# A change to a kernel

A Trainium2 kernel in raw Bass. Each change is traced through the code before it is run; then its result is given, and at the end why.

## The inputs

From the reference program:

~~~python
kernel_name = 'mk_gnn_resnorm_d1_gnn_r16_6e1e0a'
~~~

The reference program's inputs, by name, type and shape:

~~~text
x: float32 [3125, 128]
src: int32 [103125]
dst: int32 [103125]
L0_gnn_Wq1: float32 [128, 512]
L0_gnn_bq1: float32 [512]
L0_gnn_Wk1: float32 [128, 512]
L0_gnn_bk1: float32 [512]
L0_gnn_Wv1: float32 [128, 512]
L0_gnn_bv1: float32 [512]
L0_gnn_Ws1: float32 [128, 512]
L0_gnn_bs1: float32 [512]
L0_gnn_Wq2: float32 [512, 256]
L0_gnn_bq2: float32 [256]
L0_gnn_Wk2: float32 [512, 256]
L0_gnn_bk2: float32 [256]
L0_gnn_Wv2: float32 [512, 256]
L0_gnn_bv2: float32 [256]
L0_gnn_Ws2: float32 [512, 128]
L0_gnn_bs2: float32 [128]
~~~

## The kernel

This version passes the check below. Parts that the changes do not touch are left out, as marked.

~~~python
from contextlib import ExitStack
import concourse.bass as bass
import concourse.mybir as mybir
F32 = mybir.dt.float32
F16 = mybir.dt.float16
BF16 = mybir.dt.bfloat16
I32 = mybir.dt.int32
ALU = mybir.AluOpType
ACT = mybir.ActivationFunctionType
AX = mybir.AxisListType
RMAX = bass.bass_isa.ReduceOp.max
N = 3125
TP = 125
NT = N // TP
C = 128
H1, H2 = 4, 2
E = 103125
CE = 125
NCH = E // CE
CG = 11
CP = NCH // CG
PT = 4
# ... lines 23 to 33 stand in the diff
def wait(eng, sem, value):
    if not (isinstance(value, int) and value <= 0):
        eng.wait_ge(sem, value)
def tiles_of(p):
# ... lines 38 to 44 stand in the diff
            return ctx.enter_context(nc.sbuf_tensor(name, shape, dt))
        ident = sb("ident", [C, C])
        xres = sb("xres", [TP, NT, C])
        with ExitStack() as lay:
            def sb1(name, shape, dt=F32):
                return lay.enter_context(nc.sbuf_tensor(name, shape, dt))
            layer1 = {
                "featT": sb1("xT", [C, NT, 1, TP]),
                "KT": sb1("KT1", [C, H1, N]),
                "V": sb1("V1", [TP, NT, H1 * C]),
                "Wq": sb1("Wq1_sb", [C, 1, H1 * C]),
                "Ws": sb1("Ws1_sb", [C, 1, H1 * C]),
                "bq": sb1("bq1_sb", [C, H1]),
                "bs": sb1("bs1_sb", [TP, H1 * C]),
            }
            mask_and_projections(nc, x, src, dst, Wk1, bk1, Wv1, bv1, Wq1, bq1, Ws1, bs1, bs2,
                                 ident, xres, layer1, mask_dram)
            attention(nc, 1, H1, 1, layer1, mask_dram, ident, hT_dram=hT_dram)
        with ExitStack() as lay:
            def sb2(name, shape, dt=F32):
                return lay.enter_context(nc.sbuf_tensor(name, shape, dt))
            layer2 = {
                "featT": sb2("hT", [C, NT, H1, TP]),
                "KT": sb2("KT2", [C, H2, N]),
                "V": sb2("V2", [TP, NT, H2 * C]),
                "Wq": sb2("Wq2_sb", [C, H1, H2 * C]),
                "Ws": sb2("Ws2_sb", [C, H1, C]),
# ... lines 72 to 76 left out
            attention(nc, 2, H2, H1, layer2, mask_dram, ident, xres=xres, y=y, stats=stats)
            layer_norm(nc, y, stats, out)
def mask_and_projections(nc, x, src, dst, Wk, bk, Wv, bv, Wq, bq, Ws, bs, bs2,
                         ident, xres, L, mask_dram):
    xT, KT, V = L["featT"], L["KT"], L["V"]
    with ExitStack() as ctx:
        def sb(name, shape, dt=F32):
            return ctx.enter_context(nc.sbuf_tensor(name, shape, dt))
        def sem(name):
            return ctx.enter_context(nc.semaphore(name))
        Wk_sb, Wv_sb = sb("Wk1_sb", [C, H1 * C]), sb("Wv1_sb", [C, H1 * C])
# ... lines 88 to 113 stand in the diff
        s_dve = sem("dve_chain")
        s_xtp, s_xt = sem("xT_in_psum"), sem("xT_ready")
        s_kp, s_k = sem("key_in_psum"), sem("key_ready")
        s_vp, s_v = sem("value_in_psum"), sem("value_ready")
        s_ep, s_e = sem("ends_in_psum"), sem("ends_ready")
# ... lines 119 to 144 stand in the diff
                act.dma_start(Wv_sb[:, :], Wv).then_inc(s_wv, 16)
                with nc.allow_non_contiguous_dma("small bias columns"):
                    act.dma_start(bk_sb[:, :], bk.rearrange("(h c) -> c h", c=C)).then_inc(s_bias, 16)
                    act.dma_start(L["bq"][:, :], bq.rearrange("(h c) -> c h", c=C)).then_inc(s_late, 16)
                act.dma_start(bv_sb[:, :], bv.partition_broadcast(TP)).then_inc(s_bias, 16)
                act.dma_start(bs2_sb[:, :], bs2.partition_broadcast(TP)).then_inc(s_bias, 16)
                act.dma_start(L["bs"][:, :], bs.partition_broadcast(TP)).then_inc(s_late, 16)
                act.dma_start(L["Wq"][:, 0, :], Wq).then_inc(s_late, 16)
                act.dma_start(L["Ws"][:, 0, :], Ws).then_inc(s_late, 16)
                for n, g in enumerate(x_groups):
                    act.wait_ge(s_xtp, n + 1)
                    act.copy(xT[:, g[0]:g[-1] + 1, 0, :].rearrange("c t n -> c (t n)"),
                             bank[EB[n % 2]][:, 0:len(g) * TP]).then_inc(s_xt, 1)
                act.wait_ge(s_bias, 48)
                for n in range(H1 * NP):
                    h, (a, b) = n // NP, PIECES[n % NP]
                    act.wait_ge(s_kp, n + 1)
# ... lines 162 to 186 stand in the diff
                                          span[:, :, :].rearrange("p a t -> p (a t)"), CP, RMAX).then_inc(s_all, 1)
                pool.wait_ge(s_bias, 48)
# ... lines 189 to 202 stand in the diff
                def link(ins):
# ... lines 204 to 213 stand in the diff
                    if which == 0:
                        d = ends_f[:, 0, :].rearrange("p (g e) -> p g e", g=CG)
# ... lines 216 to 237 stand in the diff
                link(dve.tensor_tensor(end_c[:, :], span_all[0:1, 1, :], first_c[:, :], ALU.subtract))
                link(dve.tensor_scalar(end_c[:, :], end_c[:, :], 1.0, 1.0, ALU.max, ALU.add))
                link(dve.tensor_copy(steps_i[:, :], end_c[:, :]))
                link(dve.tensor_scalar(steps_i[:, :], steps_i[:, :], 1, None, ALU.arith_shift_right))
                link(dve.tensor_copy(steps_f[:, :], steps_i[:, :]))
                link(dve.tensor_tensor_scan(ends_cum[:, :], steps_f[:, :], zero_row[:, :], 0.0, ALU.add, ALU.add))
                link(dve.tensor_tensor(starts_f[:, :], ends_cum[:, :], steps_f[:, :], ALU.subtract))
                link(dve.scalar_tensor_tensor(offs_f[:, :], starts_f[:, :], -2.0, first_c[:, :], ALU.mult, ALU.add))
                dve.tensor_copy(table[:, 0, :], starts_f[:, :]).then_inc(s_table, 1)
                dve.tensor_copy(table[:, 1, :], ends_cum[:, :]).then_inc(s_table, 1)
                dve.tensor_copy(table[:, 2, :], offs_f[:, :]).then_inc(s_table, 1)
                dve.wait_ge(s_bias, 48)
# ... lines 250 to 271 stand in the diff
                for n, (which, g0, g1) in enumerate(e_groups):
# ... lines 273 to 282 stand in the diff
                        last = pe.transpose(bank[EB[n % 2]][:, (t - g[0]) * TP:(t - g[0] + 1) * TP],
                                            xres[:, t, :], ident[0:TP, 0:TP])
                    last.then_inc(s_xtp, 1)
                pe.wait_ge(s_xt, len(x_groups))
                pe.wait_ge(s_wk, 16)
                pe.wait_ge(s_wv, 16)
                xT_all = xT[:, :, 0, :].rearrange("c t n -> c (t n)")
                for n in range(H1 * NP):
                    h, (a, b) = n // NP, PIECES[n % NP]
                    wait(pe, s_k, n - 1)
                    pe.matmul(bank[KB[n % 2]][:, 0:b - a], Wk_sb[:, h * C:(h + 1) * C], xT_all[:, a:b],
                              start=True, stop=True).then_inc(s_kp, 1)
                    if n < NT:
# ... lines 296 to 322 stand in the diff
        def sb(name, shape, dt=F32):
            return ctx.enter_context(nc.sbuf_tensor(name, shape, dt))
        def sem(name):
            return ctx.enter_context(nc.semaphore(name))
        Wk_sb, Wv_sb = sb("Wk2_sb", [C, H1, H2 * C]), sb("Wv2_sb", [C, H1, H2 * C])
        bk_sb, bv_sb = sb("bk2_sb", [C, H2]), sb("bv2_sb", [TP, H2 * C])
        bank = [ctx.enter_context(nc.psum_tensor(f"proj_bank{i}", [C, 512], F32)) for i in range(4)]
        s_h = [sem(f"h_loaded{p}") for p in range(NP)]
        s_w, s_bias, s_late = sem("w2_loaded"), sem("bias2_loaded"), sem("late2_loaded")
        s_kp, s_k = sem("key2_in_psum"), sem("key2_ready")
        s_vp, s_v = sem("value2_in_psum"), sem("value2_ready")
        with nc.Block() as block:
            @block.sync
            def _(sp):
                for p in range(NP):
                    t0, t1 = tiles_of(p)[0], tiles_of(p)[-1] + 1
                    sp.dma_start(hT[:, t0:t1, :, :].rearrange("c t h n -> c t (h n)"),
                                 hT_dram[t0:t1].rearrange("t c n -> c t n")).then_inc(s_h[p], 16)
            @block.scalar
            def _(act):
                act.dma_start(Wk_sb[:, :, :], Wk.rearrange("(k c) n -> c k n", c=C)).then_inc(s_w, 16)
                act.dma_start(Wv_sb[:, :, :], Wv.rearrange("(k c) n -> c k n", c=C)).then_inc(s_w, 16)
                with nc.allow_non_contiguous_dma("small bias columns"):
# ... lines 346 to 351 left out
                for n in range(H2 * NP):
                    h, (a, b) = n % H2, PIECES[n // H2]
                    act.wait_ge(s_kp, n + 1)
                    act.activation(KT[:, h, a:b], bank[n % 2][:, 0:b - a], ACT.Identity,
                                   bias=bk_sb[:, h:h + 1]).then_inc(s_k, 1)
                act.wait_ge(s_late, 48)
            @block.vector
            def _(dve):
                dve.wait_ge(s_bias, 32)
                for t in range(NT):
                    dve.wait_ge(s_vp, t + 1)
                    dve.tensor_tensor(V[:, t, :], bank[2 + t % 2][0:TP, 0:H2 * C], bv_sb[:, :], ALU.add).then_inc(s_v, 1)
            @block.tensor
            def _(pe):
                pe.wait_ge(s_w, 32)
                n = 0
                for p, (a, b) in enumerate(PIECES):
                    pe.wait_ge(s_h[p], 16)
                    t0, t1 = tiles_of(p)[0], tiles_of(p)[-1] + 1
                    for h in range(H2):
                        wait(pe, s_k, n - 1)
                        for k in range(H1):
                            last = pe.matmul(bank[n % 2][:, 0:b - a], Wk_sb[:, k, h * C:(h + 1) * C],
                                             hT[:, t0:t1, k, :], start=k == 0, stop=k == H1 - 1)
                        last.then_inc(s_kp, 1)
                        n += 1
                    for t in tiles_of(p):
                        wait(pe, s_v, t - 1)
                        for k in range(H1):
                            last = pe.matmul(bank[2 + t % 2][0:TP, 0:H2 * C], hT[:, t, k, :], Wv_sb[:, k, :],
                                             start=k == 0, stop=k == H1 - 1)
                        last.then_inc(s_vp, 1)
def attention(nc, layer, H, KC, L, mask_dram, ident, hT_dram=None, xres=None, y=None, stats=None):
    featT, KT, V, Wq, Ws, bq = (L[n] for n in ("featT", "KT", "V", "Wq", "Ws", "bq"))
    W = H * C if layer == 1 else C
    LA = 4
    with ExitStack() as ctx:
        def sb(name, shape, dt=F32):
            return ctx.enter_context(nc.sbuf_tensor(f"{name}_l{layer}", shape, dt))
        def bank(name):
            return ctx.enter_context(nc.psum_tensor(f"{name}_l{layer}", [C, 512], F32))
        def sem(name):
            return ctx.enter_context(nc.semaphore(f"{name}_l{layer}"))
        QT = sb("QT", [C, H, TP])
        bq_s = sb("bq_scaled", [C, H])
        mask = sb("mask", [TP, N])
        prob = sb("prob", [TP, 2, N])
        probT = sb("probT", [TP, NP, PW])
        feat_now = sb("feat_now", [C, KC, TP])
        skip = sb("skip", [TP, W])
        rows = sb("rows", [TP, W])
        rowsT = sb("rowsT", [C, H * TP])
        piece_max = sb("piece_max", [TP, 2, NP])
# ... lines 405 to 414 stand in the diff
        s_qp, s_q = sem("query_in_psum"), sem("query_ready")
        s_score, s_seen, s_masked = sem("score_ready"), sem("score_seen"), sem("score_masked")
        s_max, s_exp = sem("max_ready"), sem("exp_ready")
        s_tp = [sem("transposed_for_act"), sem("transposed_for_dve")]
        s_t = [sem("probT_by_act"), sem("probT_by_dve")]
        s_pv = sem("values_summed")
        s_out = sem("rows_ready")
        s_sp, s_skip = sem("skip_in_psum"), sem("skip_ready")
        s_rp, s_r, s_stored = sem("rowsT_in_psum"), sem("rowsT_ready"), sem("rowsT_stored")
        s_w0, s_w1, s_w2, s_half = sem("denom_ready"), sem("inverse_ready"), sem("weight_ready"), sem("half_sum_ready")
        per = (NP - NP // 2, NP // 2)
        def over_tiles(eng, body):
            body(0)
            with eng.Fori(1, NT - 1) as t:
                body(t)
            body(NT - 1)
        def is_last(t):
            return isinstance(t, int) and t == NT - 1
        def is_first(t):
            return isinstance(t, int) and t == 0
        with nc.Block() as block:
            @block.sync
# ... lines 437 to 444 stand in the diff
                def tile(t):
                    if not is_last(t):
                        for half in range(2):
                            sp.wait_ge(s_masked, NP * (H * t + H - 1) + (LA, NP)[half])
                            load_mask(t + 1, half)
                    if layer == 1:
                        store_rowsT(t)
                load_mask(0, 0)
                load_mask(0, 1)
                over_tiles(sp, tile)
                if layer == 1:
                    sp.wait_ge(s_stored, 16 * NT)
            @block.gpsimd
            def _(pool):
                def tile(t):
                    wait(pool, s_sp, t)
                    pool.tensor_copy(feat_now[:, :, :].rearrange("c k n -> c (k n)"),
                                     featT[:, bass.ds(t, 1), :, :].rearrange("c a k n -> c (a k n)")).then_inc(s_feat, 1)
                over_tiles(pool, tile)
            @block.scalar
            def _(act):
                def query(n, h):
                    act.wait_ge(s_qp, n + 1)
                    act.activation(QT[:, h, :], B_q[:, 0:TP], ACT.Identity, bias=bq_s[:, h:h + 1],
                                   scale=SCALE).then_inc(s_q, 1)
                def tile(t):
                    for h in range(H):
                        s = t * H + h
                        act.wait_ge(s_max, s + 1)
                        act.activation(prob[:, h % 2, :], prob[:, h % 2, :], ACT.Exp, bias=neg_max[:, h % 2:h % 2 + 1],
                                       accum_out=total[:, h % 2:h % 2 + 1]).then_inc(s_exp, 1)
                        if not is_last(t):
                            query(H + s, h)
                        for p in range(0, NP, 2):
                            a, b = PIECES[p]
                            act.wait_ge(s_tp[0], per[0] * s + p // 2 + 1)
                            wait(act, s_pv, NP * (s - 1) + p + 1)
                            act.copy(probT[:, p, 0:b - a], T[0][0:TP, 0:b - a]).then_inc(s_t[0], 1)
                act.mul(bq_s[:, :], bq[:, :], SCALE).then_inc(s_bq, 1)
                act.wait_ge(s_bq, 1)
                for h in range(H):
                    query(h, h)
                over_tiles(act, tile)
            @block.vector
            def _(dve):
                def masked_scores(s, h, first_of_tile, t):
# ... lines 491 to 499 stand in the diff
                    dve.tensor_reduce(neg_max[:, h % 2:h % 2 + 1], piece_max[:, h % 2, :], AX.X, ALU.max,
                                      negate=True).then_inc(s_max, 1)
                def rows_transposed(t):
                    dve.wait_ge(s_rp, t + 1)
                    wait(dve, s_stored, 16 * t)
                    dve.tensor_scalar(rowsT[:, :], B_skip[:, 0:H * TP], 0.0, None, ALU.max).then_inc(s_r, 1)
                def tile(t):
                    for h in range(H):
                        s = t * H + h
                        if not (is_last(t) and h == H - 1):
                            masked_scores(s + 1, (h + 1) % H, h == H - 1, t + 1)
                        if layer == 1 and h == 0 and not is_first(t):
                            rows_transposed(t - 1)
                        for p in range(1, NP, 2):
                            a, b = PIECES[p]
                            dve.wait_ge(s_tp[1], per[1] * s + p // 2 + 1)
                            wait(dve, s_pv, NP * (s - 1) + p + 1)
                            dve.tensor_copy(probT[:, p, 0:b - a], T[1][0:TP, 0:b - a]).then_inc(s_t[1], 1)
                        if h == 0:
                            dve.wait_ge(s_sp, t + 1)
                            add = L["bs"][:, :] if layer == 1 else xres[:, bass.ds(t, 1), :].rearrange("p a c -> p (a c)")
                            dve.tensor_tensor(skip[:, :], B_skip[0:TP, 0:W], add, ALU.add).then_inc(s_skip, 1)
                        dve.wait_ge(s_exp, s + 1)
                        dve.tensor_scalar(denom[:, :], total[:, h % 2:h % 2 + 1], 1.0 if layer == 1 else float(H2),
                                          EPS_DENOM, ALU.mult, ALU.add).then_inc(s_w0, 1)
                        dve.wait_ge(s_w0, s + 1)
                        dve.reciprocal(inv[:, :], denom[:, :]).then_inc(s_w1, 1)
                        dve.wait_ge(s_w1, s + 1)
                        dve.scalar_tensor_tensor(weight[:, :], neg_max[:, h % 2:h % 2 + 1], NO_EDGE, inv[:, :],
                                                 ALU.is_lt, ALU.mult).then_inc(s_w2, 1)
# ... lines 530 to 536 stand in the diff
                        elif h == 0:
                            dve.scalar_tensor_tensor(rows[:, :], o, weight[:, 0:1], skip[:, :],
                                                     ALU.mult, ALU.add).then_inc(s_out, 1)
                        else:
                            dve.wait_ge(s_out, s)
                            yt = y[:, bass.ds(t, 1), :].rearrange("p a c -> p (a c)")
                            dve.scalar_tensor_tensor(yt, o, weight[:, 0:1], rows[:, :], ALU.mult, ALU.add).then_inc(s_out, 1)
                            dve.wait_ge(s_out, s + 1)
                            dve.bn_stats(stats[:, bass.ds(t, 1), :].rearrange("p a c -> p (a c)"), yt)
# ... lines 546 to 549 left out
            @block.tensor
            def _(pe):
                def query(n, t, h):
                    wait(pe, s_q, n)
                    for k in range(KC):
                        last = pe.matmul(B_q[:, 0:TP], Wq[:, k, h * C:(h + 1) * C],
# ... lines 556 to 567 stand in the diff
                    if layer == 1:
                        wait(pe, s_r, t)
                    else:
                        wait(pe, s_skip, t)
                    for k in range(KC):
                        last = pe.matmul(B_skip[0:TP, 0:W], feat_now[:, k, :], Ws[:, k, :], start=k == 0, stop=k == KC - 1)
                    last.then_inc(s_sp, 1)
                def rows_transposed(t):
                    pe.wait_ge(s_out, H * (t + 1))
                    for h in range(H):
                        last = pe.transpose(B_skip[:, h * TP:(h + 1) * TP], rows[:, h * C:(h + 1) * C], ident[0:TP, 0:TP])
                    last.then_inc(s_rp, 1)
                def transposes(s, p, h):
                    wait(pe, s_t[p % 2], per[p % 2] * s + p // 2)
                    for i, t in enumerate(tiles_of(p)):
                        last = pe.transpose(T[p % 2][0:TP, i * TP:(i + 1) * TP], prob[:, h % 2, t * TP:(t + 1) * TP],
                                            ident[0:TP, 0:TP])
                    last.then_inc(s_tp[p % 2], 1)
# ... lines 586 to 616 stand in the diff
def layer_norm(nc, y, stats, out):
    with ExitStack() as ctx:
        moments = ctx.enter_context(nc.sbuf_tensor("moments", [TP, NT, 2], F32))
        dev = ctx.enter_context(nc.sbuf_tensor("dev", [TP, NT], F32))
        eps = ctx.enter_context(nc.sbuf_tensor("eps", [TP, 1], F32))
        s_eps, s_mom, s_dev, s_inv, s_y, s_outd = (ctx.enter_context(nc.semaphore(n)) for n in
                                             ("eps_ready", "moments_ready", "dev_ready", "inv_dev_ready", "y_ready", "out_stored"))
        with nc.Block() as block:
            @block.vector
            def _(dve):
# ... lines 627 to 632 left out
                for t in range(NT):
                    dve.tensor_scalar(y[:, t, :], y[:, t, :], moments[:, t, 0:1], dev[:, t:t + 1],
                                      ALU.subtract, ALU.mult).then_inc(s_y, 1)
            @block.scalar
            def _(act):
                act.wait_ge(s_eps, 1)
                act.wait_ge(s_mom, NT)
                act.activation(dev[:, :], moments[:, :, 1], ACT.Sqrt, bias=eps[:, 0:1]).then_inc(s_dev, 1)
            @block.sync
            def _(sp):
                sp.wait_ge(s_y, NT)
                sp.dma_start(out.rearrange("(t p) c -> p t c", p=TP), y[:, :, :]).then_inc(s_outd, 16)
                sp.wait_ge(s_outd, 16)
_INS = ["x", "src", "dst"] + ["L0_gnn_" + a + b + n for n in "12" for a, b in
                              (("W", "q"), ("b", "q"), ("W", "k"), ("b", "k"), ("W", "v"), ("b", "v"), ("W", "s"), ("b", "s"))]
def kernel(**inputs):
# ... lines 649 to 654 left out
    for name in _INS:
        a = _np.ascontiguousarray(inputs[name])
        arrays[f"in_{name}"] = a
        args.append(nc.dram_tensor(f"in_{name}", a.shape, _mybir.dt.from_np(a.dtype), kind="ExternalInput").ap())
    args.append(nc.dram_tensor("out", (N, C), F32, kind="ExternalOutput").ap())
# ... lines 660 to 662 left out
~~~

## The check

Each version is built for the chip and then run in the instruction-level simulator with its race detector on. The run must end, and the outputs must be finite and agree with the reference within bounds. A version can fail by a data race, a semaphore race, a deadlock, NaN or inf, wrong values, a read of memory that it has not written, or a refusal by the build. The simulator fills memory that was never written with NaN and refuses most reads of bytes that still belong to an earlier tile.

## Change 1, to the kernel above

~~~diff
--- before.py
+++ after.py
@@ -23,11 +23,16 @@
 PW = PT * TP
 PIECES = [(a, min(a + PW, N)) for a in range(0, N, PW)]
 NP = len(PIECES)
-MID = N // 2
-PAD = -3.0 * N
+ROW_SPLIT = ((0, 112), (112, TP))
+SA = 5
+SB = N // SA
+WD = TP // SA
+NW = -(-N // (2 * WD)) * 2
+HB = -(-SB // 2)
+PAD = -1.0
+BIG = 2.0 ** 100
 SCALE = float(C) ** -0.5
-TINY = 2.0 ** -60
-NEG_SLOPE = 1e30
+ONE_UP = 1.0 + 2.0 ** -23
 NO_EDGE = 1e28
 EPS_DENOM = 1e-16
 EPS_NORM = 1e-5
@@ -38,7 +43,7 @@
     return range(PIECES[p][0] // TP, PIECES[p][1] // TP)
 def build(nc, x, src, dst, Wq1, bq1, Wk1, bk1, Wv1, bv1, Ws1, bs1,
           Wq2, bq2, Wk2, bk2, Wv2, bv2, Ws2, bs2, out):
-    mask_dram = nc.dram_tensor("mask_scratch", (NT, TP, N), F32, kind="Internal").ap()
+    mask_dram = nc.dram_tensor("mask_scratch", (NW * WD, N), F32, kind="Internal").ap()
     hT_dram = nc.dram_tensor("hT_scratch", (NT, C, H1 * TP), F32, kind="Internal").ap()
     with ExitStack() as ctx:
         def sb(name, shape, dt=F32):
@@ -88,26 +93,28 @@
         bk_sb, bv_sb = sb("bk1_sb", [C, H1]), sb("bv1_sb", [TP, H1 * C])
         bs2_sb = sb("bs2_sb", [TP, C])
         ends_i = sb("ends_i", [CP, 2, CG * CE], I32)
-        ends_f = sb("ends_f", [CP, 2, CG * CE])
-        dstE, srcE = sb("dstE", [CE, NCH + 1]), sb("srcE", [CE, NCH + 1])
-        nodes = sb("nodes", [CE, N], F16)
-        dst_hot = sb("dst_hot", [CE, 2, TP], BF16)
-        src_hot = sb("src_hot", [CE, 2, N], BF16)
+        ends_f = ends_i[:, :, :].bitcast(F32)
+        dstE, srcE = sb("dstE", [CE, NCH]), sb("srcE", [CE, NCH])
+        digit, row_of, col_of = sb("digit", [CE, NCH]), sb("row_of", [CE, NCH + 1]), sb("col_of", [CE, NCH + 1])
+        rows, cols = sb("rows", [CE, TP], F16), sb("cols", [CE, 2 * HB], F16)
+        base = sb("base", [CE, NW])
+        row_hot, col_hot = sb("row_hot", [CE, 2, TP], BF16), sb("col_hot", [CE, 2, 2 * HB], BF16)
+        ones, minus = sb("ones", [1, TP], BF16), sb("minus", [1, HB], BF16)
         zeros = sb("zeros", [CE, TP], BF16)
-        log_sb = sb("log_sb", [TP, N])
-        neg_sb = sb("neg_sb", [TP, 2, PW])
-        tiny = sb("tiny", [TP, 1])
-        win = sb("win", [CP, NT, CG])
+        one_up = sb("one_up", [TP, 1])
+        none, log = sb("none", [TP, 2, 2 * HB]), sb("log", [TP, 2, 2 * HB])
+        win = sb("win", [CP, NW, CG])
         chunk_id = sb("chunk_id", [CP, CG])
         dmin, dmax = sb("dmin", [CP, CG]), sb("dmax", [CP, CG])
-        below, touch, cand = (sb(n, [CP, NT, CG]) for n in ("below", "touch", "cand"))
-        span, span_all = sb("span", [CP, 2, NT]), sb("span_all", [CP, 2, NT])
-        first_c, steps_f, ends_cum, zero_row = (sb(n, [1, NT]) for n in ("first_c", "steps_f", "ends_cum", "zero_row"))
-        end_c = sb("end_c", [1, NT])
-        steps_i = sb("steps_i", [1, NT], I32)
-        starts_f, offs_f = sb("starts_f", [1, NT]), sb("offs_f", [1, NT])
-        table = sb("table", [1, 3, NT], I32)
-        bank = [ctx.enter_context(nc.psum_tensor(f"mask_bank{i}", [C, 512], F32)) for i in range(8)]
+        below, touch = (sb(n, [CP, NW, CG]) for n in ("below", "touch"))
+        span, span_all = sb("span", [CP, 2, NW]), sb("span_all", [CP, 2, NW])
+        first_c, steps_f, ends_cum, zero_row = (sb(n, [1, NW]) for n in ("first_c", "steps_f", "ends_cum", "zero_row"))
+        end_c = sb("end_c", [1, NW])
+        steps_i = sb("steps_i", [1, NW], I32)
+        starts_f, offs_f = sb("starts_f", [1, NW]), sb("offs_f", [1, NW])
+        table = sb("table", [1, 3, NW], I32)
+        bank = [ctx.enter_context(nc.psum_tensor(f"mask_bank{i}", [C, 512], F32)) for i in range(4)]
+        counts = [ctx.enter_context(nc.psum_tensor(f"counts{i}", [C, 2, 512], F32)) for i in range(2)]
         s_ends = [sem("dst_loaded"), sem("src_loaded")]
         s_x, s_wk, s_wv, s_bias, s_late = (sem(n) for n in ("x_loaded", "wk_loaded", "wv_loaded", "bias_loaded", "late_loaded"))
         s_ident0, s_ident, s_const = sem("ident_zeroed"), sem("ident_ready"), sem("const_ready")
@@ -119,26 +126,32 @@
         s_span, s_all = sem("span_ready"), sem("span_reduced")
         s_table = sem("table_ready")
         s_hot, s_hot_free = sem("hot_ready"), sem("hot_free")
-        s_cnt, s_cnt_free = sem("count_ready"), sem("count_free")
-        s_neg, s_seen = sem("negative_ready"), sem("logarithm_seen")
-        s_masked, s_stored = sem("mask_ready"), sem("mask_stored")
+        s_cnt = sem("count_in_psum")
+        s_none, s_log, s_masked = sem("none_ready"), sem("logarithm_ready"), sem("mask_ready")
+        s_stored = [sem("mask_stored_even"), sem("mask_stored_odd")]
+        s_cols = sem("columns_ready")
         def ends_in(eng, which, dram):
             eng.dma_start(ends_i[:, which, :], dram.rearrange("(p n) -> p n", p=CP)).then_inc(s_ends[which], 16)
         XG = 4
         x_groups = [range(a, min(a + XG, NT)) for a in range(0, NT, XG)]
         EG = 6
         e_groups = [(w, g, min(g + EG, CG)) for w in range(2) for g in range(0, CG, EG)]
-        KB, VB, EB = (0, 1), (2, 3), (4, 5)
+        KB, VB, EB = (0, 1), (2, 3), (0, 1)
         with nc.Block() as block:
             @block.sync
             def _(sp):
                 ends_in(sp, 0, dst)
                 sp.dma_start(xres[:, :, :], x.rearrange("(t p) c -> p t c", p=TP)).then_inc(s_x, 16)
                 ends_in(sp, 1, src)
-                with sp.Fori(0, NT) as w:
-                    sp.wait_ge(s_masked, (w + 1) * NP)
-                    sp.dma_start(mask_dram[bass.ds(w, 1)].rearrange("a p n -> (a p) n"), log_sb[:, :]).then_inc(s_stored, 16)
-                sp.wait_ge(s_stored, 16 * NT)
+                blocks = mask_dram.rearrange("(w j) (a b) -> w (j a) b", j=WD, a=SA)
+                with sp.Fori(0, NW // 2) as i:
+                    for u in range(2):
+                        sp.wait_ge(s_masked, 2 * i + u + 1)
+                        for r0, r1 in ROW_SPLIT:
+                            sp.dma_start(blocks[bass.ds(2 * i + u, 1), r0:r1, :].rearrange("w p b -> (w p) b"),
+                                         log[r0:r1, u, 0:SB]).then_inc(s_stored[u], 16)
+                for u in range(2):
+                    sp.wait_ge(s_stored[u], 16 * len(ROW_SPLIT) * (NW // 2))
             @block.scalar
             def _(act):
                 act.dma_start(Wk_sb[:, :], Wk).then_inc(s_wk, 16)
@@ -162,25 +175,32 @@
                     act.activation(KT[:, h, a:b], bank[KB[n % 2]][:, 0:b - a], ACT.Identity,
                                    bias=bk_sb[:, h:h + 1]).then_inc(s_k, 1)
                 act.wait_ge(s_late, 64)
-                act.wait_ge(s_const, 3)
-                with act.Fori(0, NT) as w:
-                    act.wait_ge(s_stored, 16 * w)
-                    for p, (a, b) in enumerate(PIECES):
-                        act.wait_ge(s_cnt, NP * w + p + 1)
-                        act.activation(log_sb[:, a:b], bank[p][0:TP, 0:b - a], ACT.Ln,
-                                       bias=tiny[:, 0:1], scale=2.0).then_inc(s_cnt_free, 1)
+                act.wait_ge(s_const, 4)
+                with act.Fori(0, NW // 2) as i:
+                    for u in range(2):
+                        act.wait_ge(s_cnt, 2 * i + u + 1)
+                        act.wait_ge(s_stored[u], 16 * len(ROW_SPLIT) * i)
+                        both = counts[u][0:TP, :, 0:HB]
+                        act.activation(none[:, u, :].rearrange("p (a b) -> p a b", a=2), both, ACT.Relu,
+                                       scale=-1.0).then_inc(s_none, 1)
+                        act.activation(log[:, u, :].rearrange("p (a b) -> p a b", a=2), both, ACT.Ln,
+                                       bias=one_up[:, 0:1], scale=1.0 / BIG).then_inc(s_log, 1)
             @block.gpsimd
             def _(pool):
                 pool.memset(ident[:, :], 0.0).then_inc(s_ident0, 1)
                 pool.wait_ge(s_ident0, 1)
                 pool.affine_select(out=ident[:, :], in_=ident[:, :], compare_op=ALU.not_equal, fill=1.0, base=0,
                                    pattern=[[-1, C]], channel_multiplier=1).then_inc(s_ident, 1)
-                pool.iota(win[:, :, :], [[TP, NT], [0, CG]], base=0, channel_multiplier=0,
+                pool.iota(win[:, :, :], [[WD, NW], [0, CG]], base=0, channel_multiplier=0,
                           allow_small_or_imprecise_dtypes=True).then_inc(s_const, 1)
                 pool.iota(chunk_id[:, :], [[1, CG]], base=0, channel_multiplier=CG,
                           allow_small_or_imprecise_dtypes=True).then_inc(s_const, 1)
-                pool.memset(tiny[:, :], TINY).then_inc(s_const, 1)
-                pool.iota(nodes[:, :], [[1, N]], base=-MID, channel_multiplier=0,
+                pool.iota(base[:, :], [[-TP, NW]], base=0, channel_multiplier=0,
+                          allow_small_or_imprecise_dtypes=True).then_inc(s_const, 1)
+                pool.memset(one_up[:, :], ONE_UP).then_inc(s_const, 1)
+                pool.iota(rows[:, :], [[1, TP]], base=0, channel_multiplier=0,
+                          allow_small_or_imprecise_dtypes=True).then_inc(s_const, 1)
+                pool.iota(cols[:, :], [[1, 2 * HB]], base=0, channel_multiplier=0,
                           allow_small_or_imprecise_dtypes=True).then_inc(s_const, 1)
                 pool.wait_ge(s_span, 2)
                 pool.partition_all_reduce(span_all[:, :, :].rearrange("p a t -> p (a t)"),
@@ -189,14 +209,10 @@
                 pool.wait_ge(s_xtp, len(x_groups))
                 pool.tensor_tensor(xres[:, :, :], xres[:, :, :],
                                    bs2_sb[:, :].unsqueeze(1).broadcast_to([TP, NT, C]), ALU.add).then_inc(s_const, 1)
-                with pool.Fori(0, NT) as w:
-                    for p, (a, b) in enumerate(PIECES):
-                        pool.wait_ge(s_cnt_free, NP * (w + 1) + p + 1).then_inc(s_seen, 1)
-                        pool.tensor_scalar(neg_sb[:, p % 2, 0:b - a], log_sb[:, a:b], 0.0, NEG_SLOPE, ALU.min,
-                                           ALU.mult).then_inc(s_neg, 1)
-                        pool.wait_ge(s_neg, NP * w + p + 1)
-                        pool.tensor_tensor(log_sb[:, a:b], log_sb[:, a:b], neg_sb[:, p % 2, 0:b - a],
-                                           ALU.add).then_inc(s_masked, 1)
+                with pool.Fori(0, NW // 2) as i:
+                    for u in range(2):
+                        pool.wait_ge(s_log, 2 * i + u + 3)
+                        pool.tensor_tensor(log[:, u, :], log[:, u, :], none[:, u, :], ALU.subtract).then_inc(s_masked, 1)
             @block.vector
             def _(dve):
                 chain = [0]
@@ -204,10 +220,12 @@
                     chain[0] += 1
                     ins.then_inc(s_dve, 1)
                     dve.wait_ge(s_dve, chain[0])
+                dve.memset(ones[:, :], 1.0)
+                dve.memset(minus[:, :], -BIG)
                 dve.memset(zeros[:, :], 0.0).then_inc(s_hot_free, 2)
-                dve.memset(zero_row[:, :], 0.0).then_inc(s_cnt_free, NP)
-                dve.memset(dstE[:, NCH:NCH + 1], PAD)
-                dve.memset(srcE[:, NCH:NCH + 1], PAD)
+                dve.memset(row_of[:, NCH:NCH + 1], PAD)
+                dve.memset(col_of[:, NCH:NCH + 1], PAD)
+                dve.memset(zero_row[:, :], 0.0).then_inc(s_log, 2)
                 for which in range(2):
                     dve.wait_ge(s_ends[which], 16)
                     link(dve.tensor_copy(ends_f[:, which, :], ends_i[:, which, :]))
@@ -216,22 +234,30 @@
                         dve.tensor_reduce(dmin[:, :], d, AX.X, ALU.min)
                         link(dve.tensor_reduce(dmax[:, :], d, AX.X, ALU.max))
                 dve.wait_ge(s_const, 2)
-                lo = dmin[:, :].unsqueeze(1).broadcast_to([CP, NT, CG])
-                hi = dmax[:, :].unsqueeze(1).broadcast_to([CP, NT, CG])
-                ids = chunk_id[:, :].unsqueeze(1).broadcast_to([CP, NT, CG])
+                lo = dmin[:, :].unsqueeze(1).broadcast_to([CP, NW, CG])
+                hi = dmax[:, :].unsqueeze(1).broadcast_to([CP, NW, CG])
+                ids = chunk_id[:, :].unsqueeze(1).broadcast_to([CP, NW, CG])
                 link(dve.tensor_tensor(below[:, :, :], lo, win[:, :, :], ALU.subtract))
-                link(dve.tensor_scalar(below[:, :, :], below[:, :, :], float(TP), None, ALU.is_lt))
+                link(dve.tensor_scalar(below[:, :, :], below[:, :, :], float(WD), None, ALU.is_lt))
                 link(dve.tensor_tensor(touch[:, :, :], hi, win[:, :, :], ALU.subtract))
                 link(dve.scalar_tensor_tensor(touch[:, :, :], touch[:, :, :], 0.0, below[:, :, :], ALU.is_ge, ALU.mult))
-                link(dve.scalar_tensor_tensor(cand[:, :, :], ids, -float(NCH), touch[:, :, :], ALU.add, ALU.mult))
-                dve.tensor_reduce(span[:, 0, :], cand[:, :, :], AX.X, ALU.min, negate=True).then_inc(s_span, 1)
+                link(dve.scalar_tensor_tensor(below[:, :, :], ids, -float(NCH), touch[:, :, :], ALU.add, ALU.mult))
+                link(dve.tensor_reduce(span[:, 0, :], below[:, :, :], AX.X, ALU.min, negate=True))
                 link(dve.scalar_tensor_tensor(below[:, :, :], ids, 1.0, touch[:, :, :], ALU.add, ALU.mult))
-                dve.tensor_reduce(span[:, 1, :], below[:, :, :], AX.X, ALU.max).then_inc(s_span, 1)
+                dve.tensor_reduce(span[:, 1, :], below[:, :, :], AX.X, ALU.max).then_inc(s_span, 2)
                 for n, (which, g0, g1) in enumerate(e_groups):
                     dve.wait_ge(s_ep, n + 1)
-                    to = (dstE, srcE)[which][:, 0:NCH].rearrange("e (p g) -> e g p", g=CG)[:, g0:g1, :]
-                    dve.tensor_scalar(to, bank[6 + n % 2][0:CE, 0:(g1 - g0) * CP].rearrange("e (g p) -> e g p", p=CP),
-                                      -float(MID), None, ALU.add).then_inc(s_e, 1)
+                    to = (dstE, srcE)[which][:, :].rearrange("e (p g) -> e g p", g=CG)[:, g0:g1, :]
+                    dve.tensor_copy(to, bank[EB[n % 2]][0:CE, 0:(g1 - g0) * CP].rearrange("e (g p) -> e g p", p=CP)
+                                    ).then_inc(s_e, 1)
+                dve.wait_ge(s_e, len(e_groups))
+                link(dve.tensor_scalar(digit[:, :], srcE[:, :], float(SB), None, ALU.is_ge))
+                for a in range(2, SA):
+                    link(dve.scalar_tensor_tensor(digit[:, :], srcE[:, :], float(a * SB), digit[:, :], ALU.is_ge, ALU.add))
+                dve.scalar_tensor_tensor(row_of[:, 0:NCH], dstE[:, :], float(SA), digit[:, :], ALU.mult, ALU.add
+                                         ).then_inc(s_cols, 1)
+                dve.scalar_tensor_tensor(col_of[:, 0:NCH], digit[:, :], -float(SB), srcE[:, :], ALU.mult, ALU.add
+                                         ).then_inc(s_cols, 1)
                 dve.wait_ge(s_all, 1)
                 link(dve.tensor_scalar(first_c[:, :], span_all[0:1, 0, :], -1.0, float(NCH), ALU.mult, ALU.add))
                 link(dve.tensor_scalar(first_c[:, :], first_c[:, :], float(NCH - 1), None, ALU.min))
@@ -250,22 +276,22 @@
                 for t in range(NT):
                     dve.wait_ge(s_vp, t + 1)
                     dve.tensor_tensor(V[:, t, :], bank[VB[t % 2]][0:TP, :], bv_sb[:, :], ALU.add).then_inc(s_v, 1)
-                dve.wait_ge(s_const, 4)
-                dve.wait_ge(s_e, len(e_groups))
+                dve.wait_ge(s_const, 6)
+                dve.wait_ge(s_cols, 2)
                 dve.wait_ge(s_table, 3)
-                with dve.Fori(0, NT) as w:
-                    j0 = dve.value_load(table[0:1, 0, bass.ds(w, 1)], min_val=0, max_val=NCH * NT)
-                    j1 = dve.value_load(table[0:1, 1, bass.ds(w, 1)], min_val=1, max_val=NCH * NT)
-                    off = dve.value_load(table[0:1, 2, bass.ds(w, 1)], min_val=-2 * NCH * NT, max_val=NCH)
+                with dve.Fori(0, NW) as w:
+                    j0 = dve.value_load(table[0:1, 0, bass.ds(w, 1)], min_val=0, max_val=NCH * NW)
+                    j1 = dve.value_load(table[0:1, 1, bass.ds(w, 1)], min_val=1, max_val=NCH * NW)
+                    off = dve.value_load(table[0:1, 2, bass.ds(w, 1)], min_val=-2 * NCH * NW, max_val=NCH)
                     with dve.Fori(j0, j1) as j:
                         for u in range(2):
                             c = nc.s_assert_within(2 * j + off + u, 0, NCH, skip_runtime_bounds_check_because=
                                                    "the table's chunks end at NCH, the pad column")
                             dve.wait_ge(s_hot_free, 2 * j + u + 1)
-                            dve.tensor_scalar(dst_hot[:, u, :], nodes[:, bass.ds(w * TP, TP)], dstE[:, bass.ds(c, 1)],
-                                              None, ALU.is_equal)
-                            dve.tensor_scalar(src_hot[:, u, :], nodes[:, :], srcE[:, bass.ds(c, 1)],
-                                              None, ALU.is_equal).then_inc(s_hot, 1)
+                            dve.tensor_scalar(row_hot[:, u, :], rows[:, :], row_of[:, bass.ds(c, 1)],
+                                              base[:, bass.ds(w, 1)], ALU.subtract, ALU.is_equal)
+                            dve.tensor_scalar(col_hot[:, u, :], cols[:, :], col_of[:, bass.ds(c, 1)],
+                                              BIG, ALU.is_equal, ALU.mult).then_inc(s_hot, 1)
             @block.tensor
             def _(pe):
                 pe.wait_ge(s_ident, 1)
@@ -273,10 +299,11 @@
                     pe.wait_ge(s_dve, 1 if which == 0 else 3)
                     wait(pe, s_e, n - 1)
                     for g in range(g0, g1):
-                        last = pe.transpose(bank[6 + n % 2][0:CE, (g - g0) * CP:(g - g0 + 1) * CP],
+                        last = pe.transpose(bank[EB[n % 2]][0:CE, (g - g0) * CP:(g - g0 + 1) * CP],
                                             ends_f[:, which, g * CE:(g + 1) * CE], ident[0:CP, 0:CP])
                     last.then_inc(s_ep, 1)
                 pe.wait_ge(s_x, 16)
+                pe.wait_ge(s_e, len(e_groups))
                 for n, g in enumerate(x_groups):
                     wait(pe, s_xt, n - 1)
                     for t in g:
@@ -296,27 +323,28 @@
                         wait(pe, s_v, n - 1)
                         pe.matmul(bank[VB[n % 2]][0:TP, :], xT[:, n, 0, :], Wv_sb[:, :],
                                   start=True, stop=True).then_inc(s_vp, 1)
-                pe.wait_ge(s_k, H1 * NP)
-                pe.wait_ge(s_v, NT)
-                pe.wait_ge(s_e, len(e_groups))
                 pe.wait_ge(s_table, 3)
-                with pe.Fori(0, NT) as w:
-                    j0 = pe.value_load(table[0:1, 0, bass.ds(w, 1)], min_val=0, max_val=NCH * NT)
-                    j1 = pe.value_load(table[0:1, 1, bass.ds(w, 1)], min_val=1, max_val=NCH * NT)
-                    for p, (a, b) in enumerate(PIECES):
-                        pe.wait_ge(s_cnt_free, NP * w + p + 1)
-                        pe.matmul(bank[p][0:TP, 0:b - a], zeros[:, :], nodes[:, a:b].bitcast(BF16),
-                                  start=True, stop=False, skip_group_check=True)
-                    with pe.Fori(j0, j1) as j:
-                        for u in range(2):
-                            pe.wait_ge(s_hot, 2 * j + u + 1)
-                            for p, (a, b) in enumerate(PIECES):
-                                last = pe.matmul(bank[p][0:TP, 0:b - a], dst_hot[:, u, :], src_hot[:, u, a:b],
-                                                 start=False, stop=False, skip_group_check=True)
-                            last.then_inc(s_hot_free, 1)
-                    for p, (a, b) in enumerate(PIECES):
-                        pe.matmul(bank[p][0:TP, 0:b - a], zeros[:, :], nodes[:, a:b].bitcast(BF16),
-                                  start=False, stop=True, skip_group_check=True).then_inc(s_cnt, 1)
+                with pe.Fori(0, NW // 2) as i:
+                    for v in range(2):
+                        w = 2 * i + v
+                        j0 = pe.value_load(table[0:1, 0, bass.ds(w, 1)], min_val=0, max_val=NCH * NW)
+                        j1 = pe.value_load(table[0:1, 1, bass.ds(w, 1)], min_val=1, max_val=NCH * NW)
+                        pe.wait_ge(s_log, w + 1)
+                        for a in range(2):
+                            pe.matmul(counts[v][0:TP, a, 0:HB], ones[:, :], minus[:, :], start=True, stop=False,
+                                      skip_group_check=True)
+                        with pe.Fori(j0, j1) as j:
+                            for u in range(2):
+                                pe.wait_ge(s_hot, 2 * j + u + 1)
+                                for a in range(2):
+                                    last = pe.matmul(counts[v][0:TP, a, 0:HB], row_hot[:, u, :],
+                                                     col_hot[:, u, a * HB:(a + 1) * HB], start=False, stop=False,
+                                                     skip_group_check=True)
+                                last.then_inc(s_hot_free, 1)
+                        for a in range(2):
+                            last = pe.matmul(counts[v][0:TP, a, 0:1], zeros[:, :], zeros[:, 0:1], start=False, stop=True,
+                                             skip_group_check=True)
+                        last.then_inc(s_cnt, 1)
 def projections2(nc, Wk, bk, Wv, bv, Wq, bq, Ws, L, hT_dram):
     hT, KT, V = L["featT"], L["KT"], L["V"]
     with ExitStack() as ctx:
@@ -405,10 +433,9 @@
         neg_max = sb("neg_max", [TP, 2])
         total = sb("total", [TP, 2])
         denom, inv, weight = sb("denom", [TP, 1]), sb("inv", [TP, 1]), sb("weight", [TP, 1])
-        S = [bank(f"score{i}") for i in range(2)]
+        S = [bank(f"score{i}") for i in range(3)]
         T = [bank(f"transposed{i}") for i in range(2)]
-        O = [bank(f"output{i}") for i in range(2)]
-        B_q, B_skip = bank("query"), bank("skip_rows")
+        O, B_q, B_skip = bank("output"), bank("query"), bank("skip_rows")
         s_mask = [sem("mask_a"), sem("mask_b")]
         s_feat = sem("feat_ready")
         s_bq = sem("query_bias_ready")
@@ -437,8 +464,9 @@
             def _(sp):
                 def load_mask(t, half):
                     a, b = ((0, PIECES[LA][0]), (PIECES[LA][0], N))[half]
-                    sp.dma_start(mask[:, a:b], mask_dram[bass.ds(t, 1)].rearrange("a p n -> (a p) n")[:, a:b]
-                                 ).then_inc(s_mask[half], 16)
+                    for r0, r1 in ROW_SPLIT:
+                        sp.dma_start(mask[r0:r1, a:b], mask_dram[bass.ds(t * TP + r0, r1 - r0), a:b]
+                                     ).then_inc(s_mask[half], 16)
                 def store_rowsT(t):
                     sp.wait_ge(s_r, t + 1)
                     sp.dma_start(hT_dram[bass.ds(t, 1)].rearrange("a p n -> (a p) n"), rowsT[:, :]).then_inc(s_stored, 16)
@@ -491,9 +519,9 @@
                     wait(dve, s_max, s - 1)
                     for p, (a, b) in enumerate(PIECES):
                         if first_of_tile and p in (0, LA):
-                            dve.wait_ge(s_mask[p // LA], 16 * (t + 1))
+                            dve.wait_ge(s_mask[p // LA], 16 * len(ROW_SPLIT) * (t + 1))
                         dve.wait_ge(s_score, NP * s + p + 1).then_inc(s_seen, 1)
-                        dve.tensor_tensor_reduce(out=prob[:, h % 2, a:b], in0=S[p % 2][0:TP, 0:b - a], in1=mask[:, a:b],
+                        dve.tensor_tensor_reduce(out=prob[:, h % 2, a:b], in0=S[p % 3][0:TP, 0:b - a], in1=mask[:, a:b],
                                                  scale=1.0, scalar=-3.0e38, op0=ALU.add, op1=ALU.max,
                                                  accum_out=piece_max[:, h % 2, p:p + 1]).then_inc(s_masked, 1)
                     dve.wait_ge(s_masked, NP * (s + 1))
@@ -530,7 +558,7 @@
                         dve.wait_ge(s_w2, s + 1)
                         dve.wait_ge(s_skip, t + 1)
                         dve.wait_ge(s_pv, NP * (s + 1))
-                        o = O[h % 2][0:TP, 0:C]
+                        o = O[0:TP, 0:C]
                         if layer == 1:
                             dve.scalar_tensor_tensor(rows[:, h * C:(h + 1) * C], o, weight[:, 0:1], skip[:, h * C:(h + 1) * C],
                                                      ALU.mult, ALU.add).then_inc(s_out, 1)
@@ -556,12 +584,14 @@
                                          featT[:, bass.ds(t, 1), k, :].rearrange("c a n -> c (a n)"),
                                          start=k == 0, stop=k == KC - 1)
                     last.then_inc(s_qp, 1)
-                def scores(s, h):
-                    pe.wait_ge(s_q, s + 1)
-                    for p, (a, b) in enumerate(PIECES):
-                        back = (0, -1)[p] if p < 2 else p - 1
+                def scores(s, h, pieces):
+                    if pieces[0] == 0:
+                        pe.wait_ge(s_q, s + 1)
+                    for p in pieces:
+                        a, b = PIECES[p]
+                        back = (0, -2, -1)[p] if p < 3 else p - 2
                         wait(pe, s_masked, NP * s + back)
-                        pe.matmul(S[p % 2][0:TP, 0:b - a], QT[:, h, :], KT[:, h, a:b],
+                        pe.matmul(S[p % 3][0:TP, 0:b - a], QT[:, h, :], KT[:, h, a:b],
                                   start=True, stop=True).then_inc(s_score, 1)
                 def skip_product(t):
                     pe.wait_ge(s_feat, t + 1)
@@ -586,31 +616,37 @@
                 def values(s, p, h):
                     pe.wait_ge(s_t[p % 2], per[p % 2] * s + p // 2 + 1)
                     if p == 0:
-                        wait(pe, s_out, s - 1)
+                        wait(pe, s_out, s)
                     for i, t in enumerate(tiles_of(p)):
-                        last = pe.matmul(O[h % 2][0:TP, 0:C], probT[:, p, i * TP:(i + 1) * TP],
+                        last = pe.matmul(O[0:TP, 0:C], probT[:, p, i * TP:(i + 1) * TP],
                                          V[:, t, h * C:(h + 1) * C], start=t == 0, stop=t == NT - 1)
                     last.then_inc(s_pv, 1)
                 def tile(t):
                     for h in range(H):
                         s = t * H + h
-                        if not (is_last(t) and h == H - 1):
-                            scores(s + 1, (h + 1) % H)
+                        more = not (is_last(t) and h == H - 1)
+                        if more:
+                            scores(s + 1, (h + 1) % H, range(0, NP - 2))
                         if layer == 1 and h == 0 and not is_first(t):
                             rows_transposed(t - 1)
                         if not is_last(t):
                             query(H + s, t + 1, h)
                         pe.wait_ge(s_exp, s + 1)
+                        transposes(s, 0, h)
+                        if more:
+                            scores(s + 1, (h + 1) % H, [NP - 2])
+                        transposes(s, 1, h)
+                        if more:
+                            scores(s + 1, (h + 1) % H, [NP - 1])
                         for p in range(NP):
-                            transposes(s, p, h)
-                            if p > 0:
-                                values(s, p - 1, h)
+                            values(s, p, h)
+                            if p + 2 < NP:
+                                transposes(s, p + 2, h)
                             if p == 3 and h == 0:
                                 skip_product(t)
-                        values(s, NP - 1, h)
                 for h in range(H):
                     query(h, 0, h)
-                scores(0, 0)
+                scores(0, 0, range(NP))
                 over_tiles(pe, tile)
                 if layer == 1:
                     rows_transposed(NT - 1)
~~~

### Trace

1. Hunks in order.
- Constants: SA=5, SB=625, WD=25, NW=2·ceil(3125/50)=126, HB=313, PAD=-1, BIG=2^100.
- `mask_dram` becomes (3150, 3125).
- Buffers: `ends_f` aliases `ends_i`; new `digit`, `row_of`, `col_of`, `rows`, `cols`, `base`, `none`, `log`. PSUM is 4 `bank` plus 2 two-bank `counts`.
- Semaphores: `s_log`, `s_none`, two `s_stored`, `s_cols`; EB shares banks 0 and 1 with KB.
- SP stores each window in two row parts; ACT runs Relu and Ln; Pool subtracts; DVE builds digits and one-hots; PE counts.
- Attention: three S banks, one O bank, split mask loads, reordered PE tile.

2. PSUM space. Mask phase: 4+2·2=8 banks. Attention: 3+2+1+1+1=8. Both fit exactly.

3. SBUF of the changed lines, bytes per partition.
- Old: 11000+6608+6250+500+12500+250+12500+4000+4+1100+3300+400+800+300=59512.
- New: 6600+9908+250+1252+504+500+2504+250+626+250+4+10016+5544+11088+2016+4032+1512=56856.
- The phase shrinks, and attention's SBUF lines do not change.

4. Encoding. Row is (dst−25w)·5+digit. `rows - row_of == base` means row_of = rows+125w, exact in fp32 up to 15624. `rows` reaches 124 and `cols` 625, exact in F16. Does the pad match? rows+1 is at least 1 while `base` is at most 0, and no column equals -1. Both pointer scalars are fp32, so they have the same dtype, as the Trainium skill's Vector engine page requires of two scalars in one instruction.

5. Empty window w=125 (dst from 3125). No touch gives first_c=min(825,824)=824, end_c=max(0−824,1)+1=2, one step, chunks 824 and 825. Both exist in `row_of` and `col_of` (826 columns), and neither matches, as base is -15625. In general first+2·steps−1 is at most last+1, so at most 825.

6. Values. `minus` through a K=1 product puts -BIG everywhere with start=True in each of the two banks; each edge adds BIG. The PSUM page's rule holds: the first matmul per bank clears the bits, the rest accumulate. Count 0: Relu(-x)=BIG, Ln(-1+1+2^-23) is about -15.9, so the mask is about -1.27e30. Count k: Relu gives 0, and Ln gives about ln k. The old Ln(2k) differs by a constant that softmax cancels. A row without edges has neg_max 1.27e30 above NO_EDGE=1e28, so weight 0. The masked sum stays inside fp32 and above the -3e38 seed. No NaN path appears.

7. Does the one-column closing matmul leave the other columns open? It adds zero to column 0; `skip_group_check=True` is set, and the PSUM page says the last flag has no observable effect. Its `s_cnt` increment follows the earlier matmuls, since MATMULs complete in program order.

8. `s_log`. The DVE memset adds 2. PE waits w+1: 1, 2, then 3 for w=2, which needs ACT's window 0. ACT cannot increment before `s_cnt`, which follows PE's wait on the memset, so no increment substitutes for another. Pool waits w+3, exactly window w. `none` precedes `log` on ACT, whose queue is strict FIFO, and both instructions read the same bank pair.

9. Reuse of `none[u]` and `log[u]`. ACT at trip i waits `s_stored[u]` ≥ 32i; at most 32i has been issued by then (two DMAs of 16 per trip), so all earlier stores have landed. Those followed Pool's `s_masked`, so Pool's read of `none` is done too. For i=62 the wait is 1984; SP ends on 2016.

10. Who orders `ones`, `minus`, `zeros` before PE? They come before the `zero_row` memset with its `s_log` increment on the same DVE, and PE also waits `s_table` 3, behind many linked DVE waits. `s_const`: win 1, chunk 2, base 3, one_up 4, rows 5, cols 6; ACT waits 4, DVE 6. That matches.

11. Shared banks 0/1. Ends → x: added `pe.wait_ge(s_e, len(e_groups))`. x → key: `pe.wait_ge(s_xt, len(x_groups))`. DVE reaches its four e copies without needing x, so no cycle. `s_dve` still reaches 1 and 3 at the two endpoint copies, because no link was added before them. The in-place int-to-float copy overlaps element on element exactly, 4 bytes each. `span` now adds 2 on its second reduce, with the first linked before it; `below` is rewritten only after a link.

12. DRAM shape. In "(w j) (a b) -> w (j a) b", j steps 3125=5·625, so (j a) is uniform at 625. The sliced "w p b -> (w p) b" merges a size-1 w with a mismatched stride; the passing `featT[:, bass.ds(t, 1), k, :].rearrange("c a n -> c (a n)")` does this for KC=4 as well. 126·25=3150 rows are stored; loads end at 3125. Load waits 32(t+1) match two DMAs per half, and the next pair is not issued until `s_masked` shows the half read.

13. S ring, NP=7. Piece 0 follows piece 6 of s−1 (NP·s); piece 1 follows piece 4 (NP·s−2); piece 2 follows piece 5 (NP·s−1); p≥3 follows p−3 (NP·s+p−2). `back` gives exactly these.

14. Is the PE reorder a cycle? In step s, PE issues scores(s+1) 0..4, then waits `s_exp` s+1. That needs only masked_scores(s), completed in DVE's earlier step. transposes(s,0) and (s,1) need copies 4s and 3s, all from s−1. Pieces 5 and 6 then need masks 2 and 3 of s+1, which DVE performs without PE's later work. DVE next serves rows_transposed and the odd copies, whose transposes PE issues before values(s,0) for piece 1 and after values(s,p−2) for pieces 3 and 5. No cycle.

15. Single O: `wait(pe, s_out, s)` makes values(s,0) follow DVE's read for s−1; each s increments `s_out` once. `prob` for s+1 replaces s−1, and DVE already waited `s_pv` NP·s. QT[h] is rewritten only after exp(s), after all scores(s); late pieces 5 and 6 read the other head's QT. The final head has `more` False, and scores(0) runs all seven.

16. No fault was found. The riskiest new access is PE's restart of `counts[v]` against ACT's reads, closed by `pe.wait_ge(s_log, w + 1)`; next is the shared O bank, closed by `wait(pe, s_out, s)`. Remaining doubt lies with builder handling of the sliced merge and the partial closing matmul. The forecast is a pass.

Verdict before the run: it passes the check (chance of passing: 83 in 100).

### Result

The version passed the check.

## Why change 1 passed

A near version was refused by the build:

~~~text
AssertionError: ran out of SBUF while allocating tensor span_all (dt.float32[75, 2, 126]); need 1008B, have 48B (base=229296, top=229344)
  line 695, in kernel: build(nc, *args)
  line 65, in build: mask_and_projections(nc, x, src, dst, Wk1, bk1, Wv1, bv1, Wq1, bq1, Ws1, bs1, bs2,
  line 110, in mask_and_projections: span, span_all = sb("span", [CP, 2, NW]), sb("span_all", [CP, 2, NW])
  line 89, in sb: return ctx.enter_context(nc.sbuf_tensor(name, shape, dt))
~~~

From that version to this one (the hunks that bear on the fault; 5 others are left out):

~~~diff
--- before.py
+++ after.py
@@ -94,5 +94,5 @@
         bs2_sb = sb("bs2_sb", [TP, C])
         ends_i = sb("ends_i", [CP, 2, CG * CE], I32)
-        ends_f = sb("ends_f", [CP, 2, CG * CE])
+        ends_f = ends_i[:, :, :].bitcast(F32)
         dstE, srcE = sb("dstE", [CE, NCH]), sb("srcE", [CE, NCH])
         digit, row_of, col_of = sb("digit", [CE, NCH]), sb("row_of", [CE, NCH + 1]), sb("col_of", [CE, NCH + 1])
~~~

The place most likely to break was SBUF space while the mask phase allocates. NW=126 replaces NT=25 in the window tables, so `win`, `below`, `touch` and the span rows grow. The smaller one-hot, node and log buffers pay for this and for part of the new `digit`, `row_of` and `col_of`; the rest is paid by `ends_f = ends_i[:, :, :].bitcast(F32)`, which allocates nothing.

In the near version, `ends_f = sb("ends_f", [CP, 2, CG * CE])` cost 2·1375·4 = 11000 bytes per partition. Its build stopped at `span_all`: "need 1008B, have 48B". From `span_all` on, the list still needs 1008 + 4·504 + 504 + 504 + 2·504 + 1512 = 6552 bytes, 6504 beyond the 48. The alias returns 11000, so about 4496 stay free before any padding. The deciding rule is the builder's capacity limit, as the message states it.

The alias is sound for values because `link(dve.tensor_copy(ends_f[:, which, :], ends_i[:, which, :]))` puts each 4-byte float on its own 4-byte integer, and the later printed reads use `ends_f`. `pe.wait_ge(s_dve, 1 if which == 0 else 3)` holds the transposes until the copy is done.

The trace in hindsight. The forecast was right. Step 3 decided it: its sums, recounted, give 59512 bytes before and 56856 after, and the 11000 of `ends_f` is the difference between shrinking and growing to 67856. Step 11 closed the alias.

Step 8 puts `none` before `log` by "strict FIFO", which is queue order, and Pool waits only on `s_log`, the increment of the later of the two ACT instructions. The simulator's pass does not settle that for the chip. The result does settle step 16's doubts about the builder, the sliced merge and the partial closing matmul. Step 16's choice of riskiest access was `counts[v]`; the near version failed on space.

To carry over. When a change multiplies the length of many small tables, sum the phase's bytes per partition before and after, and see which single line, such as an aliased buffer, pays for the growth. Then check that the alias overlaps its source element on element and that its readers wait for the conversion.
